# A change to a kernel

A Trainium2 kernel in Tile for eight cores. Each change is traced through the code before it is run; then its result is given, and at the end why.

## The inputs

From the reference program:

~~~python
kernel_name = 'mk_seq_preln_d2_jaxref_r8_026ea9'
~~~

The reference program's inputs, by name, type and shape, before any split over the cores:

~~~text
L0_attn_x: bfloat16 [2, 1024, 128]
L0_attn_W_Q: bfloat16 [16, 64, 128]
L0_attn_b_Q: bfloat16 [16, 64]
L0_attn_W_K: bfloat16 [16, 64, 128]
L0_attn_b_K: bfloat16 [16, 64]
L0_attn_W_V: bfloat16 [16, 64, 128]
L0_attn_b_V: bfloat16 [16, 64]
L0_attn_W_O: bfloat16 [16, 128, 64]
L0_attn_b_O: bfloat16 [128]
L0_ffn_wg_red: bfloat16 [16, 128]
L0_ffn_wg: bfloat16 [8, 16]
L0_ffn_w1: bfloat16 [8, 128, 512]
L0_ffn_b1: bfloat16 [8, 512]
L0_ffn_w2: bfloat16 [8, 512, 128]
L0_ffn_b2: bfloat16 [8, 128]
L1_attn_fc1_w: bfloat16 [128, 128]
L1_attn_fc1_b: bfloat16 [128]
L1_attn_in_proj_w: bfloat16 [512, 128]
L1_attn_conv_w: bfloat16 [256, 4]
L1_attn_conv_b: bfloat16 [256]
L1_attn_x_proj_w: bfloat16 [40, 256]
L1_attn_dt_proj_w: bfloat16 [256, 8]
L1_attn_dt_proj_b: bfloat16 [256]
L1_attn_A_log: bfloat16 [256, 16]
L1_attn_D: bfloat16 [256]
L1_attn_out_proj_w: bfloat16 [128, 256]
L1_attn_fc2_w: bfloat16 [128, 128]
L1_attn_fc2_b: bfloat16 [128]
L1_ffn_gate_w: bfloat16 [8, 128]
L1_ffn_gate_b: bfloat16 [8]
L1_ffn_rms_w: bfloat16 [8]
L1_ffn_w1: bfloat16 [8, 128, 256]
L1_ffn_b1: bfloat16 [8, 256]
L1_ffn_w2: bfloat16 [8, 256, 128]
L1_ffn_b2: bfloat16 [8, 128]
~~~

## The kernel

This version passes the check below. Parts that the changes do not touch are left out, as marked.

~~~python
import ml_dtypes
import numpy as np
import concourse.bass as bass
from concourse import mybir
BF = mybir.dt.bfloat16
F32 = mybir.dt.float32
I32 = mybir.dt.int32
AF = mybir.ActivationFunctionType
ALU = mybir.AluOpType
AX = mybir.AxisListType
ET = mybir.EngineType
G8 = [list(range(8))]
M_LIM = 6.25
C_LIM = 200.0
def input_shard_spec():
    q4 = ("core_b", "hbm")
    return {
        "L0_attn_x": ("core_a", None, None),
        "L1_attn_dt_proj_w": (q4, None),
        "L1_attn_dt_proj_b": (q4,),
        "L1_attn_A_log": (q4, None),
        "L1_attn_D": (q4,),
    }
def _consts():
    bf = ml_dtypes.bfloat16
    ident = np.eye(128, dtype=np.float32)
    sel = np.zeros((64, 8, 8, 16), np.float32)
    for cc in range(64):
        sel[cc, cc // 8, cc % 8, :] = 1.0
    red = np.ascontiguousarray(sel.transpose(2, 3, 1, 0)).reshape(128, 8 * 64)
# ... lines 31 to 38 left out
    return dict(
        ident=ident.astype(bf), identf=ident, sel=sel2.astype(bf), red=red.astype(bf),
        hmask=np.repeat(np.eye(4, dtype=np.float32), 32, 0).astype(bf),
        ineg=ineg.astype(bf), blk=blk.astype(bf),
    )
def kernel(tc, ins, outs):
    nc = tc.nc
    V, S, P, T, SP = nc.vector, nc.scalar, nc.gpsimd, nc.tensor, nc.sync
    I = {k.replace("L0_", "a_").replace("L1_", "b_"): v[(slice(None),) * len(v.shape)] for k, v in ins.items()}
    cst = {k: nc.inline_tensor(v, name="k_" + k) for k, v in _consts().items()}
    with (
        tc.sbuf_pool(name="w", bufs=1) as W,
        tc.sbuf_pool(name="wk", bufs=2) as K,
        tc.psum_pool(name="ps", bufs=2) as PS,
        nc.allow_non_contiguous_dma(reason="small weight layouts"),
        nc.allow_low_precision(reason="bf16 matmul operands"),
        tc.manual_schedule(engines={ET.PE, ET.DVE, ET.Activation, ET.Pool}),
    ):
        def big(name="big", dt=F32):
            return PS.tile([128, 1024], dt, tag="big", bufs=2, name=name)
        def acc(name="acc"):
            return PS.tile([128, 512], F32, tag="acc", bufs=1, name=name)
        def sm(name="sm", dt=F32):
            return PS.tile([128, 512 if dt == F32 else 1024], dt, tag="sm", bufs=3, name=name)
        def wt(shape, dt, name):
            return W.tile(shape, dt, name=name)
        ones = wt([128, 128], BF, "ones")
        V.memset(ones[:], 1.0)
        def warm(n):
            wp = sm("warm")
            for _ in range(n):
                T.matmul(wp[:].rearrange("p (a b) -> p a b", a=4), lhsT=ones[:], rhs=ones[:].unsqueeze(1).to_broadcast([128, 4, 128]), start=True, stop=True)
        apid = S.partition_id()
        xb = wt([128, 2, 128], BF, "xb")
        for i in range(2):
            own = S.snap((apid % 4) * 256 + i * 128)
            S.dma_start(out=xb[:, i, :], in_=I["a_attn_x"][0, bass.ds(own, 128), :])
        xs_ = [wt([128, 2, 128], BF, f"xs{j}") for j in range(4)]
        def load_x(j):
            SP.dma_start(out=xs_[j][:], in_=I["a_attn_x"][0, j * 256 : j * 256 + 256, :].rearrange("(p i) d -> p i d", p=128))
        load_x(0)
# ... lines 80 to 88 left out
        P.dma_start(out=bq[:], in_=I["a_attn_b_Q"].rearrange("(a h) (k two) -> a (h k) two", a=4, two=2))
# ... lines 90 to 95 left out
        P.dma_start(out=hmask[:], in_=cst["hmask"][:, :])
# ... lines 97 to 156 left out
        sel = wt([128, 8, 128], BF, "sel")
# ... lines 158 to 160 left out
        red = wt([128, 8, 64], BF, "red")
# ... lines 162 to 182 left out
        eps = wt([128, 1], F32, "eps")
# ... lines 184 to 195 left out
        yz = wt([64, 2, 1024], BF, "yz")
# ... lines 197 to 200 left out
        vb = V.snap(vpid // 4)
# ... lines 202 to 206 left out
        def stats(src, n, name):
            st = K.tile([128, n, 6], F32, name=name + "st", tag=f"lnst{n}")
            mv = K.tile([128, n, 2], F32, name=name + "mv", tag=f"lnmv{n}", bufs=4)
            for i in range(n):
                V.bn_stats(out=st[:, i, :], in_=src[i])
            for i in range(n):
                V.bn_aggr(out=mv[:, i, :], in_=st[:, i, :])
            return mv
        def rstd_act(mv, n, name):
            rs = K.tile([128, n], F32, name=name + "rs", tag=f"lnrs{n}", bufs=4)
            S.activation(out=rs[:], in_=mv[:, :, 1], func=AF.Ln, bias=eps[:])
            S.activation(out=rs[:], in_=rs[:], func=AF.Exp, scale=-0.5)
            return rs
        def rstd(v, n, name, e=1e-5):
            rs = K.tile([128, n], F32, name=name + "rp", tag=f"lnrp{n}", bufs=4)
            P.tensor_scalar(out=rs[:], in0=v, scalar1=e, scalar2=None, op0=ALU.add)
            P.tensor_tensor(out=rs[:], in0=rs[:], in1=mhalf[:, 0:n], op=ALU.pow)
            return rs
        def run(*lists):
            lists = [list(x) for x in lists]
            while any(lists):
                for x in lists:
                    if x:
                        x.pop(0)()
        def apply(dst, src, mv, rs, i):
            V.tensor_scalar(out=dst, in0=src, scalar1=mv[:, i, 0:1], scalar2=rs[:, i : i + 1], op0=ALU.subtract, op1=ALU.mult)
        xnT = [wt([128, 256], BF, f"xnT{j}") for j in range(4)]
        xnTo = wt([128, 256], BF, "xnTo")
        M = wt([128, 16, 128], BF, "M")
        cb = wt([128, 16], F32, "cb")
        def make_m():
            mps = [big("mp"), big("mp")]
            for a in range(4):
                for two in range(2):
                    for h in range(4):
                        r = slice(32 * h, 32 * h + 32)
                        c = slice(two * 128, two * 128 + 128)
                        o = (h % 2) * 512 + a * 128
                        T.matmul(mps[h // 2][:, o : o + 128], lhsT=wq[r, a, c], rhs=wk[r, a, c], start=(two == 0), stop=(two == 1),
                                 tile_position=(32 * h, 0), skip_group_check=True)
            return mps
        def evac_m(mps, a0, a1):
            for g in range(2):
                S.copy(M[:].rearrange("p (a h) d -> p h a d", h=4)[:, 2 * g : 2 * g + 2, a0:a1],
                       mps[g][:].rearrange("p (h a d) -> p h a d", h=2, a=4)[:, :, a0:a1])
        def ln1_apply(xn, src, mv, rs, i):
            V.tensor_scalar(out=xn[:, i, :], in0=src[:, i, :], scalar1=mv[0], scalar2=mv[1], op0=ALU.subtract, op1=ALU.mult)
        class Ln1:
            def __init__(self, src, dst, name):
                self.src, self.dst, self.name = src, dst, name
                self.xn = wt([128, 2, 128], BF, name + "xn")
            def stats(self, i=None):
                r = range(2) if i is None else (i,)
                mv = stats([self.src[:, k, :] for k in r], len(r), self.name)
                if i != 1:
                    self.rs = [None, None]
                    self.mv = [None, None]
                for n, k in enumerate(r):
                    self.mv[k] = mv[:, n, 0:1]
                return mv
            def rstd(self, mv, fast=True, i=None):
                n = 2 if i is None else 1
                rs = rstd_act(mv, n, self.name) if fast else rstd(mv[:, :, 1], n, self.name)
                for m, k in enumerate(range(2) if i is None else (i,)):
                    self.rs[k] = rs[:, m : m + 1]
            def apply(self, i=None):
                for k in range(2) if i is None else (i,):
                    V.tensor_scalar(out=self.xn[:, k, :], in0=self.src[:, k, :], scalar1=self.mv[k], scalar2=self.rs[k],
                                    op0=ALU.subtract, op1=ALU.mult)
            def tr(self, i=None):
                self.tp = sm("tp", BF)
                for k in range(2) if i is None else (i,):
                    T.transpose(self.tp[:, k * 128 : k * 128 + 128], self.xn[:, k, :], ident[:])
            def copy(self, eng, i=None):
                c = slice(0, 256) if i is None else slice(i * 128, i * 128 + 128)
                (S.copy if eng is S else V.tensor_copy)(self.dst[:, c], self.tp[:, c])
        Yall = wt([128, 32, 128], BF, "Yall")
        def make_y(i):
            qh, hq = i // 4, i % 4
            yp = sm("yp")
            for h in range(4):
                T.matmul(yp[:, h * 128 : h * 128 + 128], lhsT=M[:, 4 * hq + h, :], rhs=xnTo[:, qh * 128 : qh * 128 + 128], start=True, stop=True)
            V.tensor_add(Yall[:, 4 * i : 4 * i + 4, :], yp[:].rearrange("p (h q) -> p h q", h=4), cb[:, 4 * hq : 4 * hq + 4].unsqueeze(2).to_broadcast([128, 4, 128]))
        wvT = wt([128, 1024], BF, "wvT")
        def make_v(it):
            hq, sp = it // 4, it % 4
            vp = sm("vp")
            for i in range(2):
                T.matmul(vp[:, i * 256 : i * 256 + 256], lhsT=xnT[sp][:, i * 128 : i * 128 + 128],
                         rhs=wvT[:, hq * 256 : hq * 256 + 256], start=True, stop=True)
            V.tensor_copy(vaug[:, 2 * sp : 2 * sp + 2, 4 * hq : 4 * hq + 4, 0:64], vp[:].rearrange("p (i h k) -> p i h k", i=2, h=4))
# ... lines 298 to 304 left out
        xno.rstd(mo, i=0)
# ... lines 306 to 316 left out
        V.tensor_tensor(out=bqb[:], in0=bqT[:].unsqueeze(3).to_broadcast([128, 2, 4, 4]), in1=hmask[:].unsqueeze(1).unsqueeze(1).to_broadcast([128, 2, 4, 4]), op=ALU.mult)
        xn1[0].copy(V)
        wp = acc("wvp")
        wp = wp[:].bitcast(BF)
# ... lines 321 to 344 left out
        def flag_a():
            for a in range(2):
                m = K.tile([128, 8, 128], F32, name="msq", tag="dA", bufs=4)
                P.tensor_mul(m[:], M[:, 8 * a : 8 * a + 8, :], M[:, 8 * a : 8 * a + 8, :])
                msq.append(m)
        def flag_b(a):
            V.reduce_sum(fs[:, 4 * a : 4 * a + 4], msq[a // 2][:, 4 * (a % 2) : 4 * (a % 2) + 4, :], axis=AX.X)
        def flag_c():
            V.tensor_scalar_mul(fs[:, 0:16], fs[:, 0:16], 1.0 / M_LIM)
            V.scalar_tensor_tensor(out=fs[:, 16:32], in0=cb[:], scalar=1.0 / C_LIM, in1=cb[:], op0=ALU.mult, op1=ALU.mult)
        def flag_d():
            fp = sm("fp")
            T.matmul(fp[0:1, 0:32], lhsT=onesf[:], rhs=fs[:], start=True, stop=True)
            fm = wt([1, 1], F32, "fm")
            V.reduce_max(fm[:], fp[0:1, 0:32], axis=AX.X)
            V.tensor_scalar(out=flg[:], in0=fm[:], scalar1=1.0, scalar2=None, op0=ALU.is_gt)
# ... lines 361 to 363 left out
        def prep_wo(i):
            wp = sm("wop", BF)
            for a in range(4):
                T.transpose(wp[:, a * 128 : a * 128 + 128], wo[:, 8 * i + 2 * a : 8 * i + 2 * a + 2, :].rearrange("p h k -> p (h k)"), ident[:])
            if i == 0:
                T.transpose(wp[:, 512:520], bv[:], ident[0:8, 0:8])
            V.tensor_copy(woT[:, 4 * i : 4 * i + 4].rearrange("p a d -> p (a d)"), wp[:, 0:512])
            if i == 0:
                V.tensor_copy(bvT[:], wp[:, 512:520])
        ccol = wt([128, 1], BF, "ccol")
        def prep_crow_a():
            cp = sm("cp")
            for a in range(8):
                T.matmul(cp[:, 0:1], lhsT=woT[:, a, :], rhs=bvT[:, a : a + 1], start=(a == 0), stop=(a == 7))
            V.tensor_copy(ccol[:], cp[:, 0:1])
        def prep_crow_b():
            cp = sm("cpr")
            T.matmul(cp[0:1, 0:128], lhsT=ccol[:], rhs=ident[:], start=True, stop=False)
            T.matmul(cp[0:1, 0:128], lhsT=ones[0:1, 0:1], rhs=bo[:], start=False, stop=True)
            V.tensor_copy(crow[:], cp[0:1, 0:128])
# ... lines 384 to 386 left out
        def prep_gate_a():
            V.tensor_copy(wgf[:], wg[:])
            wgsq = wt([8, 16], F32, "wgsq")
            V.tensor_mul(wgsq[:], wgf[:], wgf[:])
            V.reduce_sum(wgn[:], wgsq[:], axis=AX.X)
        def prep_gate_s():
            P.tensor_scalar(out=wgn[:], in0=wgn[:], scalar1=1e-8, scalar2=None, op0=ALU.max)
            P.tensor_tensor(out=wgn[:], in0=wgn[:], in1=mhalf[0:8, 0:1], op=ALU.pow)
        wgrf = wt([16, 128], F32, "wgrf")
        wguT = wt([16, 8], F32, "wguT")
        def prep_gate_b():
            V.tensor_scalar_mul(wgf[:], wgf[:], wgn[:])
            V.tensor_copy(wgrf[:], wgr[:])
        def prep_gate_c():
            gp = sm("gp")
            T.transpose(gp[0:16, 0:8], wgf[:], identf[0:8, 0:8])
            V.tensor_copy(wguT[:], gp[0:16, 0:8])
        def prep_gate_d():
            gp = sm("gp2")
            T.matmul(gp[:, 0:8], lhsT=wgrf[:], rhs=wguT[:], start=True, stop=True)
            V.tensor_copy(WgT[:], gp[:, 0:8])
# ... lines 408 to 415 left out
        def prep_conv_a():
            V.tensor_copy(f1b5[:, 0:4], fc1b[:].to_broadcast([128, 4]))
            mp = sm("inpT", BF)
            for ct in range(2):
                T.transpose(mp[:, ct * 128 : ct * 128 + 128], inpx[:, ct, :], ident[:])
            T.transpose(mp[:, 256:320], inpz[:], ident[0:64, 0:64])
            V.tensor_copy(inpT[:], mp[:, 0:256])
            V.tensor_copy(zT[:], mp[:, 256:320])
        def prep_conv_b():
            mp = sm("WxTp")
            T.matmul(mp[:, 0:256], lhsT=fc1[:], rhs=inpT[:], start=True, stop=True)
            T.matmul(mp[:, 256:320], lhsT=fc1[:], rhs=zT[:], start=True, stop=True)
            for n in range(2):
                T.matmul(mp[64 * n : 64 * n + 64, 320:321], lhsT=zT[:], rhs=fc1b[:], start=True, stop=True)
            V.tensor_copy(Wx0[:], mp[:, 0:256])
            V.tensor_copy(WzT[:], mp[:, 256:320])
            V.tensor_copy(bz[:], mp[:, 320:321])
        def prep_conv_c():
            cv = cwb[:].rearrange("p c w -> p w c")
            V.tensor_mul(WxT[:, :, 64:320], Wx0[:].unsqueeze(1).to_broadcast([128, 4, 256]), cv)
            V.tensor_copy(WxT[:, :, 0:64], WxT[:, :, 256:320])
        def prep_conv_d0():
            mp = sm("bLp")
            T.matmul(mp[0:5, 0:256], lhsT=f1b5[:], rhs=inpT[:], start=True, stop=False)
            T.matmul(mp[0:5, 0:256], lhsT=e4[:], rhs=convb[:], start=False, stop=True)
            return mp
        def prep_conv_d(mp):
            V.tensor_mul(biasL[:, 64:320], mp[0:5, 0:256], cw5[:])
            V.tensor_mul(biasL[:, 0:64], mp[0:5, 192:256], cw5[:, 192:256])
        def prep_conv_e():
            mp = sm("bTp")
            for n in range(2):
                for ct in range(2):
                    c0 = (64 if n == 0 else 0) + ct * 128
                    T.matmul(mp[:, 2 * n + ct : 2 * n + ct + 1], lhsT=biasL[0:5, c0 : c0 + 128], rhs=ineg[:, 3:4], start=True, stop=True)
            V.tensor_copy(biasT[:], mp[:, 0:4])
# ... lines 452 to 455 left out
        def vcol(v):
            return (64 if v < 2 else 0) + (v % 2) * 128
        dtwT = wt([8, 64], BF, "dtwT")
        def prep_xp():
            mp = sm("xpT", BF)
            for v in range(4):
                T.transpose(mp[:, v * 40 : v * 40 + 40], xpw[:, vcol(v) : vcol(v) + 128], ident[0:40, 0:40])
            V.tensor_copy(xpTs[:].rearrange("p a b -> p (a b)"), mp[:, 0:160])
            mp = sm("dtwTp", BF)
            T.transpose(mp[0:8, 0:64], dtw[:], ident[0:64, 0:64])
            V.tensor_copy(dtwT[:], mp[0:8, 0:64])
        def prep_bc():
            for v in range(4):
                P.tensor_copy(Bl[:, v], xpTs[:, v, 8:24].unsqueeze(1).to_broadcast([128, 8, 16]))
                P.tensor_copy(Cl[:, v], xpTs[:, v, 24:40].unsqueeze(1).to_broadcast([128, 8, 16]))
        def prep_dt():
            mp = sm("dtp")
            for v in range(4):
                T.matmul(mp[:, v * 64 : v * 64 + 64], lhsT=xpw[0:8, vcol(v) : vcol(v) + 128], rhs=dtwT[:], start=True, stop=True)
            V.tensor_copy(WdT[:].rearrange("p a b -> p (a b)"), mp[:, 0:256])
        Asel = wt([128, 8, 128], BF, "Asel")
        Aex = wt([128, 16], F32, "Aex")
        diagD = wt([128, 64], BF, "diagD")
        def prep_A():
            S.activation(out=Aex[:], in_=alog[:], func=AF.Exp)
            dD = wt([128, 1], F32, "dD")
            P.tensor_copy(dD[:], dD16[:])
            for n in range(2):
                r = slice(64 * n, 64 * n + 64)
                P.tensor_scalar_mul(diagD[r, :], ident[r, 64 * n : 64 * n + 64], dD[r, :])
            P.tensor_scalar_mul(Aex[:], Aex[:], -1.0)
            P.tensor_mul(Asel[:].rearrange("p k (c n) -> p (k c) n", n=16), sel[:].rearrange("p k (c n) -> p (k c) n", n=16),
                         Aex[:].unsqueeze(1).to_broadcast([128, 64, 16]))
# ... lines 489 to 491 left out
        rwb = wt([128, 1, 8], F32, "rwb")
        c2s = wt([1, 128], BF, "c2s")
        def prep_out_a():
            mp = sm("fc2T", BF)
            T.transpose(mp[:, 0:128], fc2[:], ident[:])
            T.transpose(mp[:, 128:136], gw[:], ident[0:8, 0:8])
            V.tensor_copy(fc2T[:], mp[:, 0:128])
            V.tensor_copy(gwT[:], mp[:, 128:136])
            mp = sm("rwb")
            T.matmul(mp[:, 0:8], lhsT=ones[0:1, :], rhs=rw16[:], start=True, stop=True)
            T.matmul(mp[0:1, 128:256], lhsT=ones[0:8, 0:1], rhs=c2[:], start=True, stop=True)
            V.tensor_copy(rwb[:, 0, :], mp[:, 0:8])
            V.tensor_copy(c2s[:], mp[0:1, 128:256])
        def prep_out_b():
            mp = sm("wofp")
            for j in range(4):
                T.matmul(mp[0:64, j * 128 : j * 128 + 128], lhsT=outp[:, j * 64 : j * 64 + 64], rhs=fc2T[:], start=True, stop=True)
            V.tensor_copy(Wof[:].rearrange("p a d -> p (a d)"), mp[0:64, :])
        Ob = [wt([128, 4, 64], BF, f"Ob{i}") for i in range(8)]
        OT = wt([128, 8, 256], BF, "OT")
# ... lines 512 to 519 left out
        def norm_quad(i, op, width=4):
            rc = K.tile([128, 4, 1], F32, name="rc", tag="rc")
            ov = op[:, 0:260].rearrange("p (h k) -> p h k", h=4)
            V.reciprocal(rc[:], ov[:, :, 64:65])
            V.tensor_mul(Ob[i][:], ov[:, :, 0:64], rc[:].to_broadcast([128, 4, 64]))
        def ot_quad(i):
            qh, hq = i // 4, i % 4
            tp = sm("otp", BF)
            for a in range(2):
                T.transpose(tp[:, a * 128 : a * 128 + 128], Ob[i][:, 2 * a : 2 * a + 2, :].rearrange("p h k -> p (h k)"), ident[:])
            V.tensor_copy(OT[:, 2 * hq : 2 * hq + 2, qh * 128 : qh * 128 + 128], tp[:, 0:256].rearrange("p (a q) -> p a q", a=2))
        def chain_a0(qh, ap_=None):
            ap_ = ap_ or sm("ap_")
            for hp in range(6):
                T.matmul(ap_[:, 0:128], lhsT=OT[:, hp, qh * 128 : qh * 128 + 128], rhs=woT[:, hp, :], start=(hp == 0), stop=False)
            return ap_
        def chain_a(qh, ap_=None):
            ap_ = ap_ or chain_a0(qh)
            T.matmul(ap_[:, 0:128], lhsT=ones[0:1, :], rhs=crow[:], start=False, stop=False)
            for hp in range(6, 8):
                T.matmul(ap_[:, 0:128], lhsT=OT[:, hp, qh * 128 : qh * 128 + 128], rhs=woT[:, hp, :], start=False, stop=(hp == 7))
            V.tensor_add(x1[:, qh, :], ap_[:, 0:128], xb[:, qh, :])
            return stats([x1[:, qh, :]], 1, f"l2{qh}")
        def chain_b(qh, mv, rs=None):
            rs = rs if rs is not None else rstd(mv[:, :, 1], 1, f"l2{qh}")
            xn2 = K.tile([128, 128], F32, name="xn2", tag="xn2")
            apply(xn2[:], x1[:, qh, :], mv, rs, 0)
            return xn2
        def chain_c(qh, xn2):
            tp = sm("x2T")
            T.transpose(tp[:, 0:128], xn2[:], identf[:])
            V.tensor_copy(x2Tb[qh][:], tp[:, 0:128])
            V.tensor_copy(x2Tf[qh][:], tp[:, 0:128])
        def chain_d(qh):
            gp = sm("glog")
            T.matmul(gp[:, 0:8], lhsT=x2Tf[qh][:], rhs=WgT[:], start=True, stop=True)
            lm = K.tile([128, 1], F32, name="lm", tag="lm")
            V.reduce_max(lm[:], gp[:, 0:8], axis=AX.X)
            V.tensor_scalar(out=gsub[qh][:], in0=gp[:, 0:8], scalar1=lm[:], scalar2=None, op0=ALU.subtract)
            eq = K.tile([128, 8], F32, name="eq", tag="eq")
            V.scalar_tensor_tensor(out=eq[:], in0=gp[:, 0:8], scalar=lm[:], in1=eidx[:], op0=ALU.is_equal, op1=ALU.mult)
            first = K.tile([128, 1], F32, name="first", tag="first")
            V.reduce_max(first[:], eq[:], axis=AX.X)
            V.tensor_scalar(out=gm[qh][:], in0=eq[:], scalar1=first[:], scalar2=None, op0=ALU.is_equal)
        def gate_exp(qh, fast):
            S.activation(out=gsub[qh][:], in_=gsub[qh][:], func=AF.Exp if fast else AF.Tanh, scale=1.0 if fast else 0.5)
        def chain_e(qh, fast):
            if fast:
                V.reduce_sum(score[qh][:], gsub[qh][:], axis=AX.X)
            else:
                V.tensor_scalar(out=gsub[qh][:], in0=gsub[qh][:], scalar1=-1.0, scalar2=1.0, op0=ALU.mult, op1=ALU.add)
                V.reciprocal(gsub[qh][:], gsub[qh][:])
                V.reduce_sum(score[qh][:], gsub[qh][:], axis=AX.X)
                V.tensor_scalar(out=score[qh][:], in0=score[qh][:], scalar1=2.0, scalar2=-8.0, op0=ALU.mult, op1=ALU.add)
            V.reciprocal(score[qh][:], score[qh][:])
            V.tensor_scalar_mul(gm[qh][:], gm[qh][:], score[qh][:])
        def chain_f(qh):
            gp = sm("gmT")
            T.transpose(gp[0:8, 0:128], gm[qh][:], identf[:])
            V.tensor_copy(gmT[qh][:], gp[0:8, 0:128])
        ops = {}
        def qk(it):
            sc = big("sc")
            for i in range(2):
                T.matmul(sc[:, i * 512 : i * 512 + 512], lhsT=xnT[it % 4][:, i * 128 : i * 128 + 128],
                         rhs=Yall[:, it // 4 * 4 : it // 4 * 4 + 4, :].rearrange("p h q -> p (h q)"), start=True, stop=True)
            return sc
        def av(it):
            qd, sp = it // 4, it % 4
            if sp == 0:
                ops[qd] = acc("op")
            op = ops[qd]
            for i in range(2):
                for h in range(4):
                    T.matmul(op[:, h * 65 : h * 65 + 65], lhsT=Es[it][:, i, h * 128 : h * 128 + 128],
                             rhs=vaug[:, 2 * sp + i, 4 * (qd % 4) + h, :],
                             start=(sp == 0 and i == 0 and h == 0), stop=(sp == 3 and i == 1), skip_group_check=True)
            if sp == 3:
                norm_quad(qd, op)
        st_ = {}
        misc = {
# ... lines 601 to 617 left out
            21: [prep_crow_a],
            22: [lambda: st_.update(ap=chain_a0(0, None)), lambda: flag_b(2)],
            23: [lambda: ot_quad(4), lambda: flag_b(3), prep_crow_b],
            24: [lambda: make_y(7), flag_c],
            25: [lambda: st_.update(mv=chain_a(0, st_["ap"])), lambda: st_.update(rs=rstd(st_["mv"][:, :, 1], 1, "l20"))],
            27: [lambda: ot_quad(5), lambda: st_.update(xn2=chain_b(0, st_["mv"], st_["rs"]))],
            28: [flag_d, lambda: chain_c(0, st_["xn2"])],
# ... lines 625 to 630 left out
        for it in range(32):
            E = K.tile([128, 2, 512], BF, name="E", tag="row", bufs=13)
# ... lines 633 to 638 left out
            if 0 < it < 16:
                make_v(it)
            for f in misc.get(it, []):
                f()
        av(30)
        rv = nc.values_load(flg[0:1, 0:1], min_val=0, max_val=1,
                            skip_runtime_bounds_check_because="the flag is the result of a comparison, 0 or 1")
        warm(2)
        av(31)
        warm(2)
        def slow_attention():
            with tc.For_i(0, 16) as i:
                op = acc("sop")
                for h in range(2):
                    ss = big("ss")
                    for j in range(4):
                        T.matmul(ss[:, j * 256 : j * 256 + 256], lhsT=Yall[:, bass.ds(2 * i + h, 1), :].rearrange("p o q -> p (o q)"), rhs=xnT[j][:],
                                 start=True, stop=True)
                    nm = K.tile([128, 1], F32, name="nm", tag="nm")
                    V.reduce_max(nm[:], ss[:], axis=AX.X)
                    V.tensor_scalar_mul(nm[:], nm[:], -0.125)
                    Eq = K.tile([128, 1024], BF, name="Eq", tag="row", bufs=13)
                    S.activation(out=Eq[:], in_=ss[:], func=AF.Exp, scale=0.125, bias=nm[:])
                    tp = sm("etp", BF)
                    for st in range(8):
                        T.transpose(tp[:, st * 128 : st * 128 + 128], Eq[:, st * 128 : st * 128 + 128], ident[:])
                    Et = K.tile([128, 8, 128], BF, name="Et", tag="row", bufs=13)
                    V.tensor_copy(Et[:].rearrange("p a b -> p (a b)"), tp[:])
                    for st in range(8):
                        T.matmul(op[:, h * 65 : h * 65 + 65], lhsT=Et[:, st, :], rhs=vaug[:, st, bass.ds((i % 8) * 2 + h, 1), :].rearrange("p o k -> p (o k)"),
                                 start=(h == 0 and st == 0), stop=(st == 7), skip_group_check=True)
                rc = K.tile([128, 2, 1], F32, name="src", tag="src")
                ov = op[:, 0:130].rearrange("p (h k) -> p h k", h=2)
                V.reciprocal(rc[:], ov[:, :, 64:65])
                so = K.tile([128, 2, 64], BF, name="so", tag="so")
                V.tensor_mul(so[:], ov[:, :, 0:64], rc[:].to_broadcast([128, 2, 64]))
                tp = sm("sotp", BF)
                T.transpose(tp[:, 0:128], so[:].rearrange("p h k -> p (h k)"), ident[:])
                V.tensor_copy(OT[:].rearrange("p a q -> p (a q)")[:, bass.ds((i % 8) * 256 + (i // 8) * 128, 128)], tp[:, 0:128])
            tp = sm("obp", BF)
            for a in range(2):
                T.transpose(tp[:, a * 128 : a * 128 + 128], OT[:, 6 + a, 128:256], ident[:])
            V.tensor_copy(Ob[7][:].rearrange("p h k -> p (h k)"), tp[:, 0:256])
            mv = chain_a(0)
            chain_c(0, chain_b(0, mv))
            chain_d(0)
            gate_exp(0, True)
            chain_e(0, True)
        with tc.If(rv > 0, preferred_fallthrough_block=False):
            slow_attention()
        S.preload_act_table_set("gelu_and_others")
        hTs = {}
        accs = [[wt([128, 128], F32, f"moe{i}{o}") for o in range(2)] for i in range(2)]
        def moe_bias(s):
            ep = s % 4
            hps = big("hps")
            for o in range(2):
                T.matmul(hps[:, o * 512 : o * 512 + 512], lhsT=b1r[64 * o : 64 * o + 4, ep, :], rhs=blk[64 * o : 64 * o + 4, :], start=True, stop=True,
                         tile_position=(64 * o, 0))
            return hps
        def moe_mm1(s, hps=None):
            qh, ep = s // 4, s % 4
            hps = hps or moe_bias(s)
            for o in range(2):
                for t in range(4):
                    c = o * 512 + t * 128
                    T.matmul(hps[:, c : c + 128], lhsT=w1[ep][:, o, t * 128 : t * 128 + 128], rhs=x2Tb[qh][:], start=False, stop=True,
                             skip_group_check=True)
            hT = K.tile([128, 1024], BF, name="hT", tag="row", bufs=13)
            S.activation(out=hT[:], in_=hps[:], func=AF.Gelu)
            hTs[s] = hT
        def moe_mm2(s):
# ... lines 711 to 716 left out
            if ep == 2:
                T.matmul(yp[:, 256:384], lhsT=gmT[qh][:], rhs=b2[:], start=True, stop=True)
            def stt(o, first=None):
                V.scalar_tensor_tensor(out=accs[qh][o][:], in0=yp[:, o * 128 : o * 128 + 128], scalar=gm[qh][:, 2 * ep + o : 2 * ep + o + 1],
                                       in1=first if first is not None else accs[qh][o][:], op0=ALU.mult, op1=ALU.add)
            a0, a1 = accs[qh]
            if ep == 0:
                return [lambda: stt(0, x1[:, qh, :]), lambda: V.tensor_scalar_mul(a1[:], yp[:, 128:256], gm[qh][:, 1:2])]
            if ep == 3:
                return [lambda: stt(0),
                        lambda: V.scalar_tensor_tensor(out=x2[:, qh, :], in0=yp[:, 128:256], scalar=gm[qh][:, 7:8], in1=a0[:], op0=ALU.mult, op1=ALU.add)]
            if ep == 2:
                return [lambda: stt(0), lambda: stt(1), lambda: V.tensor_add(a1[:], a1[:], yp[:, 256:384]), lambda: V.tensor_add(a0[:], a0[:], a1[:])]
# ... lines 730 to 732 left out
        def ln3(qh, beside=()):
            mv = stats([x2[:, qh, :]], 1, f"l3{qh}")
            rs = rstd(mv[:, :, 1], 1, f"l3{qh}")
            for f in beside:
                f()
            xn3 = K.tile([128, 128], BF, name="xn3", tag="xn3")
            apply(xn3[:], x2[:, qh, :], mv, rs, 0)
            return xn3
        def ln3_t(qh, xn3):
            tp = sm("x3T", BF)
            T.transpose(tp[:, 0:128], xn3[:], ident[:])
            V.tensor_copy(x3T[qh][:], tp[:, 0:128])
        hp = moe_bias(0)
        ot_quad(7)
        ap_ = chain_a0(1)
        mv = chain_a(1, ap_)
        moe_mm1(0, hp)
        moe_mm1(1)
        xn2 = chain_b(1, mv)
        run(moe_mm2(0))
        moe_mm1(2)
        chain_f(0)
        chain_c(1, xn2)
        run(moe_mm2(1))
        chain_d(1)
        gate_exp(1, False)
        moe_mm1(3)
        chain_e(1, False)
        run(moe_mm2(2))
        moe_mm1(4)
# ... lines 763 to 769 left out
        ln3_t(0, xn3)
        moe_mm1(7)
        S.preload_act_table_set("silu_and_others")
        run(moe_mm2(6))
        prep_conv_a()
        run(moe_mm2(7))
        xn3 = ln3(1, [prep_conv_b])
        bL = prep_conv_d0()
        prep_xp()
        warm(3)
        with tc.collective(replica_groups=G8, shared_outs=[ev[:]], sems=2) as cc:
            for qh in range(2):
                if qh == 1:
                    ln3_t(1, xn3)
                inc = cc.remote_dma_broadcast_einops(ev[:, :, qh * 128 : qh * 128 + 128], x3T[qh][:], remote_sem=cc.sems[qh], repeat="R p f -> S p R f")
            for qh in range(2):
                cc.wait_inc(cc.sems[qh], inc, acquire=[ev[:]])
        prep_conv_d(bL)
        prep_conv_c()
        prep_dt()
        prep_conv_e()
        prep_bc()
        warm(5)
        xs = ev[:].rearrange("p r f -> p (r f)")
        u = wt([128, 2, 2, 512], BF, "u")
        zs = wt([128, 512], BF, "zs")
        dp = acc("dp")
        for n in range(2):
            T.matmul(dp[64 * n : 64 * n + 64, :], lhsT=dtbr[:], rhs=ones5[:], start=True, stop=False, skip_group_check=True)
        def seq(t0, cnt):
            return xs[:, bass.ds(tb * 1024 + t0, cnt)]
        def conv(n, ct, o):
            c0 = vcol(2 * n + ct)
            for w in (3, 2, 1, 0):
                d = 3 - w if n == 0 else 0
                T.matmul(o[:, d:512], lhsT=WxT[:, w, c0 : c0 + 128], rhs=seq(n * 512 + w - 3 + d, 512 - d), start=(w == 3), stop=False, skip_group_check=True)
                if w == 3 and n == 0:
                    T.matmul(o[:, 0:3], lhsT=biasL[:, c0 : c0 + 128], rhs=ineg[:, 0:3], start=False, stop=False, skip_group_check=True)
            S.activation(out=u[:, n, ct, :], in_=o[:, 0:512], func=AF.Silu, bias=biasT[:, 2 * n + ct : 2 * n + ct + 1])
        conv(0, 0, sm("up00"))
        conv(0, 1, sm("up01"))
        zp = big("zp")
        for m in range(2):
            T.matmul(zp[0:64, m * 512 : m * 512 + 512], lhsT=WzT[:], rhs=seq(m * 512, 512), start=True, stop=True)
        for m in range(2):
            S.activation(out=zs[64 * m : 64 * m + 64, :], in_=zp[0:64, m * 512 : m * 512 + 512], func=AF.Silu, bias=bz[0:64, :])
        prep_out_a()
        prep_out_b()
        conv(1, 0, sm("up10"))
        conv(1, 1, big("up11"))
        S.preload_act_table_set("natural_log_exp_and_others")
        for ct in range(2):
            for n in range(2):
                T.matmul(dp[64 * n : 64 * n + 64, :], lhsT=WdT[:, 2 * n + ct, :], rhs=u[:, n, ct, :], start=False, stop=(ct == 1), skip_group_check=True)
        sp1 = wt([128, 512], F32, "sp1")
        S.activation(out=sp1[:], in_=dp[:], func=AF.Exp)
        S.activation(out=sp1[:], in_=sp1[:], func=AF.Ln, bias=1.0)
        Bb = wt([128, 1024], BF, "Bb")
        Cb = wt([128, 1024], BF, "Cb")
        def bc(dst, lw):
            bp = big("bp")
            for n in range(2):
                for ct in range(2):
                    T.matmul(bp[:, n * 512 : n * 512 + 512], lhsT=lw[:, 2 * n + ct].rearrange("p a b -> p (a b)"), rhs=u[:, n, ct, :],
                             start=(ct == 0), stop=(ct == 1))
            S.copy(dst[:], bp[:])
        bc(Bb, Bl)
        dt = wt([128, 512], BF, "dt")
        V.scalar_tensor_tensor(out=dt[:], in0=dp[:], scalar=88.0, in1=sp1[:], op0=ALU.max, op1=ALU.min)
        du = wt([128, 512], BF, "du")
        for n in range(2):
            r = slice(64 * n, 64 * n + 64)
            V.tensor_mul(du[r, :], dt[r, :], u[r, n, 0, :])
        def dta(k):
            ap2 = big("dA")
            for n in range(2):
                r = slice(64 * n, 64 * n + 64)
                T.matmul(ap2[:, n * 512 : n * 512 + 512], lhsT=Asel[r, k, :], rhs=dt[r, :], start=True, stop=True)
            dA = K.tile([128, 1024], F32, name="dA", tag="dA", bufs=4)
            S.activation(out=dA[:], in_=ap2[:], func=AF.Exp)
            return dA
        def dbu(k):
            dup = big("dup")
            for n in range(2):
                r = slice(64 * n, 64 * n + 64)
                T.matmul(dup[:, n * 512 : n * 512 + 512], lhsT=sel[r, k, :], rhs=du[r, :], start=True, stop=True)
            dBu = K.tile([128, 1024], BF, name="dBu", tag="row", bufs=13)
            if k == 0:
                V.tensor_mul(dBu[:], dup[:], Bb[:])
            else:
                dus = K.tile([128, 1024], BF, name="dus", tag="row", bufs=13)
                S.copy(dus[:], dup[:])
                P.tensor_mul(dBu[:], dus[:], Bb[:])
            return dBu
        ya = acc("ya")
        dA, dB = {}, {}
        def prepare(k):
            dA[k] = dta(k)
            dB[k] = dbu(k)
        dB[0] = dbu(0)
        dA[0] = dta(0)
        dB[1] = dbu(1)
        dA[1] = dta(1)
        bc(Cb, Cl)
        for n in range(2):
            r = slice(64 * n, 64 * n + 64)
            T.matmul(ya[r, :], lhsT=diagD[r, :], rhs=u[r, n, 0, :], start=True, stop=False, skip_group_check=True)
        prepare(2)
        def reduce_k(k, hc):
            for n in range(2):
                T.matmul(ya[64 * n : 64 * n + 64, :], lhsT=red[:, k, :], rhs=hc[:, n * 512 : n * 512 + 512], start=False, stop=(k == 7),
                         skip_group_check=True)
        pend = []
        for k in range(8):
            hs = K.tile([128, 1024], BF, name="hs", tag="row", bufs=13)
            hc = K.tile([128, 1024], BF, name="hc", tag="row", bufs=13)
            if k < 7:
                V.tensor_tensor_scan(out=hs[:], data0=dA[k][:], data1=dB[k][:], initial=0.0, op0=ALU.mult, op1=ALU.add)
                if k + 3 < 8:
                    prepare(k + 3)
                (P if k in (2, 4, 6) else V).tensor_mul(hc[:], hs[:], Cb[:])
            else:
                for n in range(2):
                    c = slice(n * 512, n * 512 + 512)
                    V.tensor_tensor_scan(out=hs[:, c], data0=dA[k][:, c], data1=dB[k][:, c], initial=0.0 if n == 0 else hs[:, 511:512], op0=ALU.mult, op1=ALU.add)
                    V.tensor_mul(hc[:, c], hs[:, c], Cb[:, c])
            pend.append((k, hc))
            while len(pend) > 2:
                reduce_k(*pend.pop(0))
        for a in pend:
            reduce_k(*a)
        for n in range(2):
            r = slice(64 * n, 64 * n + 64)
            V.tensor_mul(yz[:, bass.ds(vb, 1), n * 512 : n * 512 + 512].rearrange("p o f -> p (o f)"), ya[r, :], zs[r, :])
        ey = wt([64, 8, 256], BF, "ey")
        with tc.collective(replica_groups=G8, shared_outs=[ey[:]], sems=1) as cc:
            (recv,) = cc.sems
            inc = cc.remote_dma_broadcast_einops(ey[:], yz[:].rearrange("p b (s f) -> p (b s) f", s=4), remote_sem=recv, rearrange="R p S f -> S p R f")
            cc.wait_inc(recv, inc, acquire=[ey[:]])
        S.preload_act_table_set("gelu_and_others")
        warm(7)
        x3 = wt([128, 2, 128], F32, "x3")
        x4T = [wt([128, 128], BF, f"x4T{i}") for i in range(2)]
        mvs, rss = [], []
        eyv = ey[:].rearrange("p o (i f) -> p o f i", i=2)
        for i in range(2):
            mp = sm("mo")
            T.matmul(mp[:, 0:128], lhsT=ones[0:1, :], rhs=fc2b[:], start=True, stop=False)
            for r in range(4):
                T.matmul(mp[:, 0:128], lhsT=eyv[:, bass.ds(tb * 4 + r, 1), :, i].rearrange("p o f -> p (o f)"), rhs=Wof[:, r, :],
                         start=False, stop=(r == 3))
            V.tensor_add(x3[:, i, :], mp[:, 0:128], x2[:, i, :])
            mvs.append(stats([x3[:, i, :]], 1, f"l4{i}"))
            rss.append(rstd(mvs[i][:, :, 1], 1, f"l4{i}"))
        def ffn_bias(a, hps):
            for o in range(2):
                T.matmul(hps[o], lhsT=c1r[64 * o : 64 * o + 4, a, :], rhs=blk[64 * o : 64 * o + 4, :], start=True, stop=True, tile_position=(64 * o, 0))
            return hps
        def ffn_mm1(i, a, hps):
            for o in range(2):
                for j in range(4):
                    k = a * 8 + o * 4 + j
                    T.matmul(hps[o][:, j * 128 : j * 128 + 128], lhsT=v1w[:, k // 2, (k % 2) * 128 : (k % 2) * 128 + 128], rhs=x4T[i][:], start=False, stop=True,
                             skip_group_check=True)
        def ffn_gelu(hp):
            hT = K.tile([128, 1024], BF, name="hT1", tag="row", bufs=13)
            if isinstance(hp, list):
                for o in range(2):
                    S.activation(out=hT[:, o * 512 : o * 512 + 512], in_=hp[o][:], func=AF.Gelu)
            else:
                S.activation(out=hT[:], in_=hp[:], func=AF.Gelu)
            return hT
        def banks(hp):
            return [hp[o][:] for o in range(2)] if isinstance(hp, list) else [hp[:, o * 512 : o * 512 + 512] for o in range(2)]
        hp00, hp01 = big("hp00"), big("hp01")
        for a, hp in ((0, hp00), (1, hp01)):
            ffn_bias(a, banks(hp))
        warm(5)
        xn4 = wt([128, 2, 128], BF, "xn4")
        def ln4(i):
            apply(xn4[:, i, :], x3[:, i, :], mvs[i], rss[i], 0)
            tp = sm("x4T", BF)
            T.transpose(tp[:, 0:128], xn4[:, i, :], ident[:])
            V.tensor_copy(x4T[i][:], tp[:, 0:128])
        def gate(i):
            o = gp[:, i * 8 : i * 8 + 8]
            T.matmul(o, lhsT=x4T[i][:], rhs=gwT[:], start=True, stop=False)
            T.matmul(o, lhsT=ones[0:1, :], rhs=gb[:], start=False, stop=True)
        ln4(0)
        warm(1)
        ffn_mm1(0, 0, banks(hp00))
        h0 = [ffn_gelu(hp00)]
        ln4(1)
        ffn_mm1(0, 1, banks(hp01))
        h0.append(ffn_gelu(hp01))
        hp10 = [acc("hp10"), sm("hp10")]
        ffn_bias(0, banks(hp10))
        gp = sm("g1")
        gate(0)
        gate(1)
        ffn_mm1(1, 0, banks(hp10))
        l1 = wt([128, 2, 8], F32, "l1")
        V.tensor_copy(l1[:].rearrange("p a e -> p (a e)"), gp[:, 0:16])
        sq = wt([128, 2, 8], F32, "sq")
        V.tensor_mul(sq[:], l1[:], l1[:])
        V.tensor_mul(l1[:], l1[:], rwb[:].to_broadcast([128, 2, 8]))
        ms = wt([128, 2], F32, "ms")
        V.reduce_sum(ms[:], sq[:], axis=AX.X)
        lm1 = wt([128, 2], F32, "lm1")
        V.reduce_max(lm1[:], l1[:], axis=AX.X)
        rm = rstd(ms[:], 2, "rms", e=8.0 * float(np.finfo(np.float32).eps))
        for i in range(2):
            V.tensor_scalar(out=l1[:, i, :], in0=l1[:, i, :], scalar1=lm1[:, i : i + 1], scalar2=rm[:, i : i + 1], op0=ALU.subtract, op1=ALU.mult)
        th1 = wt([128, 2, 8], F32, "th1")
        ng = wt([128, 2], F32, "ng")
        def gate1():
            S.activation(out=th1[:], in_=l1[:], func=AF.Tanh, scale=float(np.sqrt(8.0)))
            V.tensor_scalar(out=th1[:], in0=th1[:], scalar1=-1.0, scalar2=1.0, op0=ALU.mult, op1=ALU.add)
            V.reciprocal(th1[:], th1[:])
            V.reduce_sum(ng[:], th1[:], axis=AX.X)
            V.tensor_scalar(out=ng[:], in0=ng[:], scalar1=2e-6, scalar2=1.0 - 8e-6, op0=ALU.mult, op1=ALU.add)
            V.reciprocal(ng[:], ng[:])
        eo = [wt([128, 8, 128], BF, f"eo{i}") for i in range(2)]
        xo = [wt([128, 128], BF, f"xo{i}") for i in range(2)]
        def ffn_out(yp, hT, a):
            if a == 0:
                T.matmul(yp[:, 0:128], lhsT=ones[0:1, :], rhs=c2s[:], start=True, stop=False)
            for k in range(8 * a, 8 * a + 8):
                T.matmul(yp[:, 0:128], lhsT=hT[:, (k % 8) * 128 : (k % 8) * 128 + 128], rhs=v2w[:, k, :], start=False, stop=(k == 15))
        def fin(i, yp):
            V.scalar_tensor_tensor(out=xo[i][:], in0=yp[:, 0:128], scalar=ng[:, i : i + 1], in1=x3[:, i, :], op0=ALU.mult, op1=ALU.add)
        h1 = [ffn_gelu(hp10)]
        gate1()
        hp11 = big("hp11")
        ffn_bias(1, banks(hp11))
        ffn_mm1(1, 1, banks(hp11))
        h1.append(ffn_gelu(hp11))
        y0 = sm("yp1")
        ffn_out(y0, h0[0], 0)
# ... lines 1009 to 1019 left out
        for i, eng in enumerate((SP, S)):
            eng.dma_start(out=outs[0][:, :, :].flatten().rearrange("(r j p d) -> j p r d", r=8, j=2, p=128)[i], in_=eo[i][:])
~~~

## The check

Each version is built for the chip and then run in the instruction-level simulator with its race detector on. The run must end, and the outputs must be finite and agree with the reference within bounds. A version can fail by a data race, a semaphore race, a deadlock, NaN or inf, wrong values, a read of memory that it has not written, or a refusal by the build. The simulator fills memory that was never written with NaN and refuses most reads of bytes that still belong to an earlier tile. Tile gives a tile its slot at its first write; tiles of one tag take their slots in the order in which the code first writes them, while other ready work may be reordered; a deadlock over slots is found when the kernel is built. The race detector takes semaphore waits and drains, with what follows from them, as order. Queue order serves between TensorE's matmuls and transposes, except in the row-tile case below; on another engine it does not order a compute instruction's write after an earlier compute instruction's read, whatever the distance. It also counts as data races, when nothing orders them, two engines on one PSUM bank and 32-partition quadrant, reads included; two matmuls from different row tiles of one tiling mode into one bank and quadrant; and two Pool instructions in which different Q7 cores both read or both write the same 16 partitions, the cores being counted from each operand's start partition. A wait on an engine's compute instruction covers its earlier compute instructions. Most reads of SBUF or PSUM bytes last written under another tensor's name are refused, padding included.

## Change 1, to the kernel above

~~~diff
--- before.py
+++ after.py
@@ -64,10 +64,10 @@
             return W.tile(shape, dt, name=name)
         ones = wt([128, 128], BF, "ones")
         V.memset(ones[:], 1.0)
-        def warm(n):
-            wp = sm("warm")
+        def warm(n, kind=None):
+            wp = (kind or sm)("warm")
             for _ in range(n):
-                T.matmul(wp[:].rearrange("p (a b) -> p a b", a=4), lhsT=ones[:], rhs=ones[:].unsqueeze(1).to_broadcast([128, 4, 128]), start=True, stop=True)
+                T.matmul(wp[:, 0:512].rearrange("p (a b) -> p a b", a=4), lhsT=ones[:], rhs=ones[:].unsqueeze(1).to_broadcast([128, 4, 128]), start=True, stop=True)
         apid = S.partition_id()
         xb = wt([128, 2, 128], BF, "xb")
         for i in range(2):
@@ -645,7 +645,7 @@
                             skip_runtime_bounds_check_because="the flag is the result of a comparison, 0 or 1")
         warm(2)
         av(31)
-        warm(2)
+        ap_ = chain_a0(1)
         def slow_attention():
             with tc.For_i(0, 16) as i:
                 op = acc("sop")
@@ -684,6 +684,7 @@
             chain_d(0)
             gate_exp(0, True)
             chain_e(0, True)
+            chain_a0(1, ap_)
         with tc.If(rv > 0, preferred_fallthrough_block=False):
             slow_attention()
         S.preload_act_table_set("gelu_and_others")
@@ -744,7 +745,6 @@
             V.tensor_copy(x3T[qh][:], tp[:, 0:128])
         hp = moe_bias(0)
         ot_quad(7)
-        ap_ = chain_a0(1)
         mv = chain_a(1, ap_)
         moe_mm1(0, hp)
         moe_mm1(1)
@@ -776,7 +776,7 @@
         xn3 = ln3(1, [prep_conv_b])
         bL = prep_conv_d0()
         prep_xp()
-        warm(3)
+        warm(3, big)
         with tc.collective(replica_groups=G8, shared_outs=[ev[:]], sems=2) as cc:
             for qh in range(2):
                 if qh == 1:
@@ -789,7 +789,7 @@
         prep_dt()
         prep_conv_e()
         prep_bc()
-        warm(5)
+        warm(5, big)
         xs = ev[:].rearrange("p r f -> p (r f)")
         u = wt([128, 2, 2, 512], BF, "u")
         zs = wt([128, 512], BF, "zs")
@@ -849,65 +849,92 @@
             S.activation(out=dA[:], in_=ap2[:], func=AF.Exp)
             return dA
         def dbu(k):
-            dup = big("dup")
+            dBu = K.tile([128, 1024], BF, name="dBu", tag="row", bufs=13)
+            dup = [sm("dup0"), sm("dup0")] if k == 0 else big("dup")
             for n in range(2):
                 r = slice(64 * n, 64 * n + 64)
-                T.matmul(dup[:, n * 512 : n * 512 + 512], lhsT=sel[r, k, :], rhs=du[r, :], start=True, stop=True)
-            dBu = K.tile([128, 1024], BF, name="dBu", tag="row", bufs=13)
-            if k == 0:
-                V.tensor_mul(dBu[:], dup[:], Bb[:])
-            else:
+                c = slice(n * 512, n * 512 + 512)
+                T.matmul(dup[n][:] if k == 0 else dup[:, c], lhsT=sel[r, k, :], rhs=du[r, :], start=True, stop=True)
+                if k == 0:
+                    V.tensor_mul(dBu[:, c], dup[n][:], Bb[:, c])
+            if k > 0:
                 dus = K.tile([128, 1024], BF, name="dus", tag="row", bufs=13)
                 S.copy(dus[:], dup[:])
                 P.tensor_mul(dBu[:], dus[:], Bb[:])
             return dBu
-        ya = acc("ya")
-        dA, dB = {}, {}
-        def prepare(k):
-            dA[k] = dta(k)
-            dB[k] = dbu(k)
+        dA, dB, hS, hC = {}, {}, {}, {}
+        def scan(k, halves=1):
+            hS[k] = K.tile([128, 1024], BF, name="hs", tag="row", bufs=13)
+            for n in range(halves):
+                c = slice(n * 1024 // halves, (n + 1) * 1024 // halves)
+                V.tensor_tensor_scan(out=hS[k][:, c], data0=dA[k][:, c], data1=dB[k][:, c], initial=0.0 if n == 0 else hS[k][:, 511:512],
+                                     op0=ALU.mult, op1=ALU.add)
+        def times_c(k, engs):
+            hC[k] = K.tile([128, 1024], BF, name="hc", tag="row", bufs=13)
+            for n, eng in enumerate(engs):
+                c = slice(n * 1024 // len(engs), (n + 1) * 1024 // len(engs))
+                eng.tensor_mul(hC[k][:, c], hS[k][:, c], Cb[:, c])
+        def reduce_k(k, last=False):
+            for n in range(2):
+                T.matmul(ya[n][64 * n : 64 * n + 64, :], lhsT=red[:, k, :], rhs=hC[k][:, n * 512 : n * 512 + 512], start=False, stop=last,
+                         skip_group_check=True)
+        dA[0] = dta(0)
         dB[0] = dbu(0)
-        dA[0] = dta(0)
         dB[1] = dbu(1)
         dA[1] = dta(1)
+        dB[2] = dbu(2)
         bc(Cb, Cl)
+        ya = [acc("ya0"), sm("ya1")]
         for n in range(2):
             r = slice(64 * n, 64 * n + 64)
-            T.matmul(ya[r, :], lhsT=diagD[r, :], rhs=u[r, n, 0, :], start=True, stop=False, skip_group_check=True)
-        prepare(2)
-        def reduce_k(k, hc):
-            for n in range(2):
-                T.matmul(ya[64 * n : 64 * n + 64, :], lhsT=red[:, k, :], rhs=hc[:, n * 512 : n * 512 + 512], start=False, stop=(k == 7),
-                         skip_group_check=True)
-        pend = []
-        for k in range(8):
-            hs = K.tile([128, 1024], BF, name="hs", tag="row", bufs=13)
-            hc = K.tile([128, 1024], BF, name="hc", tag="row", bufs=13)
-            if k < 7:
-                V.tensor_tensor_scan(out=hs[:], data0=dA[k][:], data1=dB[k][:], initial=0.0, op0=ALU.mult, op1=ALU.add)
-                if k + 3 < 8:
-                    prepare(k + 3)
-                (P if k in (2, 4, 6) else V).tensor_mul(hc[:], hs[:], Cb[:])
-            else:
-                for n in range(2):
-                    c = slice(n * 512, n * 512 + 512)
-                    V.tensor_tensor_scan(out=hs[:, c], data0=dA[k][:, c], data1=dB[k][:, c], initial=0.0 if n == 0 else hs[:, 511:512], op0=ALU.mult, op1=ALU.add)
-                    V.tensor_mul(hc[:, c], hs[:, c], Cb[:, c])
-            pend.append((k, hc))
-            while len(pend) > 2:
-                reduce_k(*pend.pop(0))
-        for a in pend:
-            reduce_k(*a)
+            T.matmul(ya[n][r, :], lhsT=diagD[r, :], rhs=u[r, n, 0, :], start=True, stop=False, skip_group_check=True)
+        dA[2] = dta(2)
+        dB[3] = dbu(3)
+        dA[3] = dta(3)
+        scan(0)
+        scan(1)
+        times_c(0, [V])
+        reduce_k(0)
+        dB[4] = dbu(4)
+        dA[4] = dta(4)
+        scan(2)
+        dB[5] = dbu(5)
+        dA[5] = dta(5)
+        times_c(1, [P])
+        scan(3)
+        times_c(2, [V])
+        reduce_k(2)
+        dB[6] = dbu(6)
+        dA[6] = dta(6)
+        reduce_k(1)
+        scan(4)
+        dB[7] = dbu(7)
+        dA[7] = dta(7)
+        times_c(3, [P])
+        scan(5)
+        times_c(4, [V])
+        times_c(5, [V, P])
+        reduce_k(4)
+        warm(4, big)
+        scan(6)
+        reduce_k(3)
+        reduce_k(5)
+        warm(4, big)
+        scan(7)
+        times_c(6, [V])
+        reduce_k(6)
+        times_c(7, [V, V])
+        reduce_k(7, last=True)
         for n in range(2):
             r = slice(64 * n, 64 * n + 64)
-            V.tensor_mul(yz[:, bass.ds(vb, 1), n * 512 : n * 512 + 512].rearrange("p o f -> p (o f)"), ya[r, :], zs[r, :])
+            V.tensor_mul(yz[:, bass.ds(vb, 1), n * 512 : n * 512 + 512].rearrange("p o f -> p (o f)"), ya[n][r, :], zs[r, :])
         ey = wt([64, 8, 256], BF, "ey")
         with tc.collective(replica_groups=G8, shared_outs=[ey[:]], sems=1) as cc:
             (recv,) = cc.sems
             inc = cc.remote_dma_broadcast_einops(ey[:], yz[:].rearrange("p b (s f) -> p (b s) f", s=4), remote_sem=recv, rearrange="R p S f -> S p R f")
             cc.wait_inc(recv, inc, acquire=[ey[:]])
         S.preload_act_table_set("gelu_and_others")
-        warm(7)
+        warm(8, big)
         x3 = wt([128, 2, 128], F32, "x3")
         x4T = [wt([128, 128], BF, f"x4T{i}") for i in range(2)]
         mvs, rss = [], []
@@ -944,7 +971,7 @@
         hp00, hp01 = big("hp00"), big("hp01")
         for a, hp in ((0, hp00), (1, hp01)):
             ffn_bias(a, banks(hp))
-        warm(5)
+        warm(2)
         xn4 = wt([128, 2, 128], BF, "xn4")
         def ln4(i):
             apply(xn4[:, i, :], x3[:, i, :], mvs[i], rss[i], 0)
@@ -956,7 +983,6 @@
             T.matmul(o, lhsT=x4T[i][:], rhs=gwT[:], start=True, stop=False)
             T.matmul(o, lhsT=ones[0:1, :], rhs=gb[:], start=False, stop=True)
         ln4(0)
-        warm(1)
         ffn_mm1(0, 0, banks(hp00))
         h0 = [ffn_gelu(hp00)]
         ln4(1)
@@ -972,14 +998,14 @@
         V.tensor_copy(l1[:].rearrange("p a e -> p (a e)"), gp[:, 0:16])
         sq = wt([128, 2, 8], F32, "sq")
         V.tensor_mul(sq[:], l1[:], l1[:])
-        V.tensor_mul(l1[:], l1[:], rwb[:].to_broadcast([128, 2, 8]))
         ms = wt([128, 2], F32, "ms")
         V.reduce_sum(ms[:], sq[:], axis=AX.X)
+        rm = rstd(ms[:], 2, "rms", e=8.0 * float(np.finfo(np.float32).eps))
+        V.tensor_mul(l1[:], l1[:], rwb[:].to_broadcast([128, 2, 8]))
         lm1 = wt([128, 2], F32, "lm1")
         V.reduce_max(lm1[:], l1[:], axis=AX.X)
-        rm = rstd(ms[:], 2, "rms", e=8.0 * float(np.finfo(np.float32).eps))
-        for i in range(2):
-            V.tensor_scalar(out=l1[:, i, :], in0=l1[:, i, :], scalar1=lm1[:, i : i + 1], scalar2=rm[:, i : i + 1], op0=ALU.subtract, op1=ALU.mult)
+        V.tensor_sub(l1[:], l1[:], lm1[:].unsqueeze(2).to_broadcast([128, 2, 8]))
+        V.tensor_mul(l1[:], l1[:], rm[:].unsqueeze(2).to_broadcast([128, 2, 8]))
         th1 = wt([128, 2, 8], F32, "th1")
         ng = wt([128, 2], F32, "ng")
         def gate1():
~~~

### Trace

1. The diff, hunk by hunk.
- `warm(n, kind=None)`: writes `wp[:, 0:512]` of an `sm` or a `big` tile.
- `ap_ = chain_a0(1)` replaces the second `warm(2)` before the `If`. It holds one `sm` slot across the `If`.
- `chain_a0(1, ap_)` is added at the end of `slow_attention`, and the later `ap_ = chain_a0(1)` is removed.
- `warm(3, big)`, `warm(5, big)`: move from tag `sm` to tag `big`.
- `dbu`: for k = 0, two `sm` tiles `dup0` replace one `big`, and the multiply is done by halves.
- `ya` becomes `[acc("ya0"), sm("ya1")]`. The scan loop is unrolled by hand over tags `row` (13), `dA` (4) and `big` (2).
- `warm(8, big)`, `warm(2)`: counts and tags change, and `warm(1)` goes.
- Gate: `rstd` moves earlier, and two broadcast tensor ops on `l1` replace the `tensor_scalar` loop.

2. `warm`. An `sm` tile in F32 has 512 columns, so `[:, 0:512]` is the whole tile. On a `big` tile it is the first 2 KiB bank of two. One matmul writes 512 fp32, one bank, and nothing reads the tile. PSUM totals 2×2 + 1 + 3 = 8 banks, as before.

3. Moved `chain_a0(1)`: are its operands written? It reads `OT[:, hp, 128:256]` for hp 0 to 5, so it needs `ot_quad(4)`, `ot_quad(5)` and `ot_quad(6)`. The first two are at trips 22 to 27. `ot_quad(6)` is not printed; the `misc` entries of the last trips are left out. In the old text only `ot_quad(7)` stands between the `If` and `chain_a0(1)`, so quad 6 belongs to the hidden part of the table, before the `If`. `woT` was already read by `chain_a0(0)` at trip 22. `ot_quad(7)` supplies hp 6 and 7, and those are read only in `chain_a(1, ap_)`, which still follows it.

4. Does the held `sm` slot starve the slow path? Three slots less `ap_` leaves two. The loop body takes `etp` twice and `sotp` once, and each is read by a `V.tensor_copy` before the next is needed. `obp`, `ap_`, `x2T` and `glog` after it are likewise read one at a time. No cycle arises. The first `warm(2)` before `av(31)` has no reader to wait for.

5. Slow-path value of `ap_`. `slow_attention` rewrites `OT`, so the sums made before the `If` are stale when the flag is 1. `chain_a0(1, ap_)` repeats them with `start=(hp == 0)`, which the Trainium skill's PSUM page describes as clearing the bank's written bits and overwriting; later ones add. `chain_a` then adds `crow`, hp 6 and hp 7. When the flag is 0, the first sums are used. Both paths agree with the old one.

6. Does that restart, in a group left with `stop=False`, trouble a group check? The code has a `skip_group_check` option, and `chain_a0` does not set it. The Trainium skill does not say what that check covers. On the machine the restart is sound. This stays a residual doubt, not a finding.

7. `dbu(0)`. n = 0: rows 0:64 of `sel` and `du` go into the first `dup0`; n = 1: rows 64:128 go into the second. These are different row tiles in different banks, so no row-tile conflict. Each bank is one tile of 512 fp32, read whole by `V.tensor_mul(dBu[:, c], dup[n][:], Bb[:, c])`, one PSUM input and one SBUF input. Both halves of `dBu` are written before `scan(0)`. `bc(Bb, Bl)` precedes.

8. `ya`. `ya0` in `acc` waits for `dp`, whose readers, the `Exp` and the `dt` op, come earlier. `ya1` takes an `sm` slot; both `dup0` tiles have their reads earlier in the code. From `ya1`'s first write to the final `yz` multiply no other `sm` tile is asked for, since the warms between are `big`. Partitions 0:64 lie in `ya0` and 64:128 in `ya1`; `start=True` in the `diagD` matmul clears exactly those quadrants. The full-row `reduce_k` matmuls follow in the TensorE queue. PSUM writes from it land in issue order.

9. Are all terms summed once? Calls run 0, 2, 1, 4, 3, 5, 6, 7, with `last=True` at 7. Each `hC[k]` is made above its call: `hC1` by Pool before `reduce_k(1)`, `hC3` by Pool before `reduce_k(3)`, `hC5` by Vector on 0:512 and Pool on 512:1024, disjoint columns. `scan(7)` uses `halves=1`, one 1024-column scan, which up to rounding equals the old two chained at column 511.

10. Tag `dA`, four slots: 0 to 3 fill it. `dta(4)` needs `scan(0)`, `dta(5)` needs `scan(1)`, `dta(6)` needs `scan(2)`, `dta(7)` needs `scan(3)`. Each scan is above its `dta`.

11. Tag `row`, 13 slots, by first write: dB0, dus1, dB1, dus2, dB2, dus3, dB3, hS0, hS1, hC0, dus4, dB4, hS2 fill them. Whichever free slot each later tile takes, paired in that order each has a release to count on: dus5 dB0's (scan 0), dB5 dus1's, hC1 dB1's (scan 1), hS3 dus2's, hC2 dB2's (scan 2), dus6 dus3's, dB6 dB3's (scan 3), hS4 hS0's, dus7 hS1's (`times_c(1)` on Pool, ahead of Pool's dB6), dB7 hC0's (`reduce_k(0)`). The tail: hS5 dB4's (scan 4), hS6 dB5's (scan 5), hS7 hC1's (`reduce_k(1)`), hC6 hS3's (`times_c(3)`), hC7 hC2's (`reduce_k(2)`). Every release is earlier in the code than its taker, so these waits point only backwards.

12. Tag `big`: each `ap2`, `dup` and `bp` is read by a Scalar copy or `Exp` right after it is written. `warm(4, big)` takes a slot after those reads. Later `hp00` and `hp01` follow `warm(8, big)`: full-row warm matmuls and row-tiled bias matmuls belong to different tiling modes, and `ffn_bias` sends o = 0 and o = 1 to different banks.

13. Final reads. `V.tensor_mul(..., ya[n][r, :], zs[r, :])` keeps both inputs on the same start partition, one in PSUM. It reads only rows that were written.

14. Gate. `sq` is taken from `l1` before the `rwb` multiply, as before. `rm` depends on `ms` alone, so its move is harmless. `lm1` and `rm` are [128,2], broadcast to [128,2,8], and both are written earlier. Same arithmetic: (l1 − lm1)·rm. In-place F32 operands start on partition 0.

15. Weighing. No race, cycle or unwritten read was found. The riskiest new access is the accumulator held open across the `If`; the `start` at hp 0 in `chain_a0(1, ap_)` starts it anew for the taken branch. The hidden last trips and the group check remain the doubt. The forecast is a pass.

Verdict before the run: it passes the check (chance of passing: 80 in 100).

### Result

The version deadlocked.

~~~text
concourse.bass_interp.DeadlockException: Deadlock detected!
Tile etp_1232 (needed by I-1209, BassTileLoopBlock from kernel.py::650) is waiting for a slot of tag 'sm' of pool 'ps' (bufs=3); only 1 of that tag's slots is held (by ap__1201), but this control-flow block can't start until as many are free as its body uses.
If the tiles on a line above must be live at the same time, raise bufs= for their tag or give some of them another tag.
Core 0 deadlocked waiting for tile slot etp_1232 (space=PSUM, bytes=262144, tag=Some("sm_ps_101")) in instruction I-1209
Core 0, ins I-1288, InstMatmult from kernel.py::680 deadlocked waiting for instruction I-1286, InstTensorCopy from kernel.py::677 to complete in instruction I-1288
Core 0, ins I-1288, InstMatmult from kernel.py::680 deadlocked waiting for instruction I-1285, InstMatmult from kernel.py::676 to start in instruction I-1288
Core 0, ins I-1288, InstMatmult from kernel.py::680 deadlocked waiting for instruction I-1209, BassTileLoopBlock from kernel.py::650 to start in instruction I-1288
Core 0, ins I-1289, InstMatmult from kernel.py::680 deadlocked waiting for instruction I-1286, InstTensorCopy from kernel.py::677 to complete in instruction I-1289
Core 0, ins I-1289, InstMatmult from kernel.py::680 deadlocked waiting for instruction I-1288, InstMatmult from kernel.py::680 to start in instruction I-1289
Core 0, ins I-1289, InstMatmult from kernel.py::680 deadlocked waiting for instruction I-1285, InstMatmult from kernel.py::676 to start in instruction I-1289
Core 0, ins I-1290, InstTensorCopy from kernel.py::681 deadlocked waiting for instruction I-1288, InstMatmult from kernel.py::680 to complete in instruction I-1290
Core 0, ins I-1290, InstTensorCopy from kernel.py::681 deadlocked waiting for instruction I-1289, InstMatmult from kernel.py::680 to complete in instruction I-1290
[cut]
~~~

## Trying a fix

The message says that loop block I-1209 of `slow_attention` needs `sm` slots, `etp_1232` among them. Tag `sm` has 3, one is held by `ap__1201`, and the block starts only when all the slots its body uses are free. One trip names three `sm` tiles: `etp` for h = 0 and for h = 1, and `sotp`. The change moved `ap_ = chain_a0(1)` above the `If`, while its reader `chain_a(1, ap_)` stays below, so only 2 slots can be free: 2 < 3. I-1288 and the lines after it merely follow; the message is cut. A repair that keeps `ap_` in its `sm` slot across the `If` must bring the body down to two. `big` and `acc` offer no spare slot either, as the body fills both. The last `etp` has been read before `sotp` is written, so its bank can serve again and the moved sums stay.

~~~diff
--- before.py
+++ after.py
@@ -673,5 +673,4 @@
                 so = K.tile([128, 2, 64], BF, name="so", tag="so")
                 V.tensor_mul(so[:], ov[:, :, 0:64], rc[:].to_broadcast([128, 2, 64]))
-                tp = sm("sotp", BF)
                 T.transpose(tp[:, 0:128], so[:].rearrange("p h k -> p (h k)"), ident[:])
                 V.tensor_copy(OT[:].rearrange("p a q -> p (a q)")[:, bass.ds((i % 8) * 256 + (i // 8) * 128, 128)], tp[:, 0:128])
~~~

The body now names two `sm` tiles and two slots are free beside `ap_`. The output transpose writes the second `etp` tile, whose copy to `Et` is an earlier read that Tile orders; shape and type match. After the loop `obp`, the first-half sums, `x2T` and `glog` need slots one after another. The risk is that the enclosing `If` counts these together, or that the rebuilt scan section hides a second slot fault; its recounted waits all point backwards. Chance of passing: 77 in 100.

The patched version passed the check.

The run confirms that two `sm` tiles fit in the loop body beside the held `ap_`; the patched version was not run on a chip. The patch cures the fault for the check and keeps the moved sums. It gives up only the third tile: `so` already depends on the copy out of the last `etp`. "`big` and `acc` offer no spare slot" does not rule out `big`: nothing held outside occupies it at entry, and both `ss` tiles have been read before `sotp` is written, so `sotp` from `big` is another repair to try. It was not run.

## Why change 1 failed

The deciding rule comes from the message: the block "can't start until as many are free as its body uses". The quick release of each tile inside the body does not help, because the slots are demanded at entry. In the earlier passing kernel `ap_` was first written after the `If`, and the `warm(2)` tile there has no reader to keep it, so all three slots could be free.

On a chip. The build stops while the instructions are being ordered, so no program exists and nothing reaches a chip.

The trace in hindsight. Step 4 went wrong. It counted correctly, "`etp` twice and `sotp` once", and correctly left two free slots. It then closed on "No cycle arises" because each tile is read before the next is needed. That treats the loop as if it claimed slots tile by tile, as straight-line code does; whether a control-flow block claims them at entry was never asked.

The printed code supplied every number for the rule. Step 15 did name the accumulator held open across the `If` as the riskiest access, but closed it by its values, through `start` at hp 0, and not by its slot.

Step 6's doubt about the group check stays open: the patched version keeps that restart and passes, but with these inputs the flag is 0, so the restart is not executed. It also passes with the allocations of steps 10 and 11 unchanged.

To carry over. When a change makes a pooled tile live across an `If` or a `For_i` that does not itself use that tile, count the tiles of its tag that the body uses, up to `bufs`, and compare them with the slots left free at entry. Do not count on the release of a slot inside the body to lower that demand.
